# A change to a kernel

A Trainium2 kernel in raw Bass. Each change is traced through the code before it is run; then its result is given, and at the end why.

## The inputs

The reference program's inputs, by name, type and shape:

~~~text
x: float32 [4, 256, 256]
itok_BxS_13_99985: int32 [4, 256]
ctx_2048: float32 [4, 256, 256]
itok_BxS_0_1023: int32 [4, 256]
mask_BxSx4224_bf0: bool [4, 256, 528]
L0_ffn_gate_w: float32 [256, 768]
L0_ffn_up_w: float32 [256, 768]
L0_ffn_down_w: float32 [768, 256]
L0_ffn_gate_scale: float32 [768]
L0_ffn_up_scale: float32 [768]
L0_ffn_down_scale: float32 [256]
L1_ffn_w1: float32 [704, 256]
L1_ffn_w2: float32 [256, 704]
L1_ffn_w3: float32 [704, 256]
L2_xattn_wq: float32 [256, 256]
L2_xattn_wk: float32 [256, 256]
L2_xattn_wv: float32 [256, 256]
L2_xattn_wo: float32 [256, 256]
L2_ffn_gate_w: float32 [1024, 256]
L2_ffn_gate_b: float32 [1024]
L2_ffn_val_w: float32 [1024, 256]
L2_ffn_val_b: float32 [1024]
L2_ffn_out_w: float32 [256, 1024]
L2_ffn_out_b: float32 [256]
L3_xattn_W_kvc: float32 [256, 64]
L3_xattn_W_dq: float32 [256, 96]
L3_xattn_W_uq: float32 [96, 2048]
L3_xattn_W_qr: float32 [96, 1024]
L3_xattn_W_uk: float32 [64, 2048]
L3_xattn_W_kr: float32 [64, 64]
L3_xattn_W_uv: float32 [64, 2048]
L3_xattn_W_o: float32 [2048, 256]
L3_ffn_gate_w: float32 [256, 64]
L3_ffn_gate_proj_w: float32 [64, 256, 96]
L3_ffn_up_proj_w: float32 [64, 256, 96]
L3_ffn_down_proj_w: float32 [64, 96, 256]
~~~

## The kernel

This version passes the check below. Parts that the changes do not touch are left out, as marked.

~~~python
from contextlib import ExitStack
import numpy as np
import concourse.bass as bass
from concourse import mybir
F32 = mybir.dt.float32
F32R = mybir.dt.float32r
BF16 = mybir.dt.bfloat16
F16 = mybir.dt.float16
FP8 = mybir.dt.float8e4
I32 = mybir.dt.int32
U32 = mybir.dt.uint32
ALU = mybir.AluOpType
# ... lines 13 to 16 left out
D = 256
# ... lines 18 to 23 left out
CAP = 192
FIRST, LAST = 4, 62
# ... lines 26 to 42 left out
        self.sem, self.base = sem, base
    def at(self, n):
        return self.sem, self.base + n
# ... lines 46 to 60 left out
        self.nc, self.at = nc, at
# ... lines 62 to 73 left out
NW, NX, NY, AHEAD = 12, 6, 8, 1
def memory(nc, ctx, m):
    m.B = [ctx.enter_context(nc.psum_tensor(f"bank{i}", [P, 512], F32)) for i in range(8)]
# ... lines 77 to 83 left out
    m.ident, m.ones, m.before = [a(n, [P, P]) for n in ("ident", "ones", "before")]
# ... lines 85 to 180 left out
    a.at = al.at
# ... lines 182 to 253 left out
    m.sg7 = [a(f"sg7{i}", [96, 512]) for i in range(3)]
    m.h7 = [a(f"h7{i}", [96, 512]) for i in range(3)]
    m.h7h, m.h7l = [[a(f"h7{n}{i}", [96, 512], F32R) for i in range(3)] for n in "hl"]
    assert a.at == rest + NW * 5120 + 12 * 2048
    m.xe7 = a("xe7", [P, NX, 3, ROW])
    m.x7h, m.x7l = [[a(f"x7{n}{i}", [P, 2, 2 * CAP], F32R) for i in range(3)] for n in "hl"]
# ... lines 260 to 298 left out
def mm3(T, out, lh, ll, rh, rl, first, last, **kw):
    T.matmul(out, lh, rh, start=first, stop=False, **kw)
    T.matmul(out, lh, rl, start=False, stop=False, **kw)
    return T.matmul(out, ll, rh, start=False, stop=last, **kw)
# ... lines 303 to 307 left out
class Norm:
# ... lines 309 to 317 left out
        V, m = self.nc.vector, self.m
# ... lines 319 to 323 left out
        V, m = self.nc.vector, self.m
# ... lines 325 to 328 left out
        G, m = self.nc.gpsimd, self.m
# ... lines 330 to 333 left out
        V, m = self.nc.vector, self.m
# ... lines 335 to 341 left out
        G, m = self.nc.gpsimd, self.m
# ... lines 343 to 347 left out
        A, m = self.nc.scalar, self.m
# ... lines 349 to 353 left out
        G, m = self.nc.gpsimd, self.m
# ... lines 355 to 362 left out
    def tensor_turn(self, g):
        T, m = self.nc.tensor, self.m
        T.wait_ge(*self.applied(g))
        if g >= 2:
            T.wait_ge(*self.htl.at(g - 1))
        for c in range(2):
            for j in range(2):
                i = T.transpose(m.B[g % 2][:, c * 256 + j * 128:c * 256 + j * 128 + 128],
                                m.HN[:, 2 * g + j, c * 128:c * 128 + 128], m.ident[:])
        i.then_inc(self.tr.sem, 1)
    def scalar_high(self, g):
        A, m = self.nc.scalar, self.m
# ... lines 375 to 377 left out
    def vector_low(self, g):
        V, m = self.nc.vector, self.m
        w = slice(256 * g, 256 * g + 256)
        V.wait_ge(*self.hth.at(g + 1))
        V.tensor_tensor(m.HTl[:, :, w], m.B[g % 2][:].rearrange("p (c n) -> p c n", c=2),
                        m.HTh[:, :, w].bitcast(F32), ALU.subtract).then_inc(self.htl.sem, 1)
# ... lines 384 to 391 left out
def begin(nc, io, m, sig):
# ... lines 393 to 400 left out
        S = nc.sync
# ... lines 402 to 420 left out
    def gpsimd():
        G, c = nc.gpsimd, m.const
        G.memset(m.ident[:], 0.0).then_inc(c.sem, 1)
        G.wait_ge(*c.at(1))
        G.affine_select(out=m.ident[:], in_=m.ident[:], compare_op=ALU.not_equal, fill=1.0, base=0,
                        pattern=[[-1, P]], channel_multiplier=1).then_inc(c.sem, 1)
# ... lines 427 to 433 left out
        G.affine_select(out=m.before[:], in_=m.ones[:], compare_op=ALU.is_ge, fill=0.0, base=-1,
                        pattern=[[1, P]], channel_multiplier=-1).then_inc(c.sem, 1)
# ... lines 436 to 440 left out
        G.tensor_copy(m.identb[:], m.ident[:]).then_inc(c.sem, 1)
        G.wait_ge(*c.at(14))
    return {"sync": sync, "gpsimd": gpsimd}
def l0x(nc, io, m, sig):
    T, V, A, G, B = nc.tensor, nc.vector, nc.scalar, nc.gpsimd, m.B
# ... lines 446 to 449 left out
    up, gate, hid, hidh, hidl, down = [sig(n, c) for n, c in (
# ... lines 451 to 488 left out
    def tensor_up(n):
        T.wait_ge(*norm.htl.at(2 * n + 2))
        T.wait_ge(*m.ctl.at(1))
        for f in range(2):
# ... lines 493 to 496 left out
            i.then_inc(up.sem, 1)
    def few_bank(e):
        return B[2 + e // 2][:, e % 2 * 256:e % 2 * 256 + 256].rearrange("p (f n) -> p f n", f=2)
    def tensor_up_few(part):
        if part == 0:
            T.wait_ge(*rowl.at(1))
            T.wait_ge(*hid.at(2))
# ... lines 504 to 521 left out
    def tensor_down(n):
        T.wait_ge(*hidl.at(2 * n + 2))
        if n == 0:
            T.wait_ge(*norm.htl.at(4))
        for j in range(2):
            b = 4 * n + j
            for i2 in range(2):
                q = (2 * j + i2) * 128
                for f in range(2):
                    i = mm3(T, B[b][:, i2 * 256:i2 * 256 + 256], m.u0h[n][:, f, q:q + 128], m.u0l[n][:, f, q:q + 128],
                            m.CTh[:, 3, f, :], m.CTl[:, 3, f, :], f == 0, f == 1)
            i.then_inc(down.sem, 1)
# ... lines 534 to 573 left out
    def scalar_gate(n):
        for f in range(2):
            A.wait_ge(*up.at(2 * n + f + 1))
            if n:
                A.wait_ge(*hid.at(f + 1))
            A.activation(m.sl[f][:], B[2 + 2 * n + f][:], ACT.Silu).then_inc(gate.sem, 1)
    def scalar_high(n):
        for f in range(2):
            A.wait_ge(*hid.at(2 * n + f + 1))
# ... lines 583 to 587 left out
    def scalar_gate_few(part):
        A.wait_ge(*upc.at(part + 1))
        A.activation(m.slc[:, part_of(part)], few_banks(part), ACT.Silu).then_inc(gatec.sem, 1)
# ... lines 591 to 658 left out
    def vector_hidden(n):
        for f in range(2):
            V.wait_ge(*gate.at(2 * n + f + 1))
            V.tensor_tensor(m.u0[n][:, f, :], B[2 + 2 * n + f][:], m.sl[f][:], ALU.mult).then_inc(hid.sem, 1)
# ... lines 663 to 769 left out
def l0x_wide(nc, io, m, sig):
    T, V, A, G, B = nc.tensor, nc.vector, nc.scalar, nc.gpsimd, m.B
# ... lines 772 to 775 left out
    up, gate, hid, hidh, hidl, down = [sig(n, 16) for n in ("up", "gate", "hid", "hid_hi", "hid_lo", "down")]
# ... lines 777 to 781 left out
    def tensor_up(k):
# ... lines 783 to 787 left out
        for f in range(2):
# ... lines 789 to 792 left out
            i.then_inc(up.sem, 1)
    def tensor_down(k):
        n, e = divmod(k, 4)
        T.wait_ge(*hidl.at(2 * k + 2))
        for j in range(2):
            b = (0, 1, 6, 7)[(2 * k + j) % 4]
            if k == 0:
                T.wait_ge(*norm.htl.at(3 + j))
            if k == 6:
                T.wait_ge(*nxt.htl.at(1 + j))
            for i2 in range(2):
                q = (2 * j + i2) * 128
                for f in range(2):
                    i = mm3(T, B[b][:, i2 * 256:i2 * 256 + 256], m.u0h[k % 2][:, f, q:q + 128],
                            m.u0l[k % 2][:, f, q:q + 128], m.CTh[:, e, f, :], m.CTl[:, e, f, :], f == 0, f == 1)
            i.then_inc(down.sem, 1)
# ... lines 809 to 825 left out
    def scalar():
# ... lines 827 to 833 left out
        for k in range(8):
            for f in range(2):
                A.wait_ge(*up.at(2 * k + f + 1))
                A.activation(m.sl[f][:], B[bank(k, f)][:], ACT.Silu).then_inc(gate.sem, 1)
                A.wait_ge(*hid.at(2 * k + f + 1))
# ... lines 839 to 879 left out
    def vector():
# ... lines 881 to 895 left out
        for k in range(9):
# ... lines 897 to 907 left out
            if k < 8:
                for f in range(2):
                    V.wait_ge(*gate.at(2 * k + f + 1))
                    V.tensor_tensor(m.u0[k % 2][:, f, :], B[bank(k, f)][:], m.sl[f][:],
                                    ALU.mult).then_inc(hid.sem, 1)
# ... lines 913 to 939 left out
def l0f(nc, io, m, sig):
    T, V, A, G, S, B = nc.tensor, nc.vector, nc.scalar, nc.gpsimd, nc.sync, m.B
# ... lines 942 to 947 left out
    up, gate, hid, hidh, hidl = [sig(n, 12) for n in ("up", "gate", "hid", "hid_hi", "hid_lo")]
# ... lines 949 to 952 left out
    before = m.l0x_over
# ... lines 954 to 968 left out
    def tensor_up(k):
# ... lines 970 to 975 left out
        if k >= 2:
            T.wait_ge(*hid.at(k - 1))
        c6 = slice(i6 * 128, i6 * 128 + 128)
        w = slice(n * 512, n * 512 + 512)
        for bank, wt in ((bg, gwv), (bu, uwv)):
# ... lines 981 to 984 left out
        i.then_inc(up.sem, 1)
    def tensor_down(q):
        n, f = divmod(q, 6)
        T.wait_ge(*hidl.at(q + 1))
        if q == 0:
            T.wait_ge(*norm.htl.at(4))
        if q == 6:
            T.wait_ge(*scaled.at(4))
        for i in range(4):
            c = slice(i * 128, i * 128 + 128)
            T.matmul(B[down_bank[i]][:, 0:256], m.hh[:, q % 4, c], dwv[:, f, :], start=(f == 0), stop=False)
            r = T.matmul(B[down_bank[i]][:, 0:256], m.hl[:, q % 4, c], dwv[:, f, :], start=False, stop=(f == 5))
            if f == 5:
                r.then_inc(down.sem, 1)
        if f < 5:
            r.then_inc(part.sem, 1)
# ... lines 1001 to 1012 left out
    def scalar():
        A.wait_ge(*m.ld_scale.at(48))
        A.wait_ge(*m.ld_ctx.at(16))
        for k in range(12):
            A.wait_ge(*up.at(k + 1))
            A.activation(m.sg0[k % 2][:], B[2 + 2 * (k % 2)][:], ACT.Silu,
                         scale=m.gs[:, k % 6:k % 6 + 1]).then_inc(gate.sem, 1)
# ... lines 1020 to 1023 left out
            A.wait_ge(*hid.at(k + 1))
# ... lines 1025 to 1032 left out
    def vector():
        V.wait_ge(*m.ld_scale.at(48))
        for k in range(12):
# ... lines 1036 to 1039 left out
            V.wait_ge(*gate.at(k + 1))
            if k >= 3:
                V.wait_ge(*hidl.at(k - 2))
            V.scalar_tensor_tensor(m.hf[k % 3][:], B[3 + 2 * (k % 2)][:], m.us[:, k % 6:k % 6 + 1],
                                   m.sg0[k % 2][:], ALU.mult, ALU.mult).then_inc(hid.sem, 1)
# ... lines 1045 to 1082 left out
def l1x(nc, io, m, sig):
    T, V, A, G, S, B = nc.tensor, nc.vector, nc.scalar, nc.gpsimd, nc.sync, m.B
    norm, prev = m.next_norm, m.xfinal
# ... lines 1086 to 1099 left out
    def sync():
        S.wait_ge(*prev(NT - 1))
# ... lines 1102 to 1106 left out
        for s in range(2):
            half = slice(64 * s, 64 * s + 64)
            S.dma_start(m.cosa[half, :], io["cosa"][half, s, :]).then_inc(m.tabld.sem, 16)
# ... lines 1110 to 1177 left out
    def tensor_turn(k):
        t, heads = pair(k)
        for i in heads:
            T.wait_ge(*ex.at(2 * k + i % 2 + 1))
            if k >= 1:
                T.wait_ge(*pt.at(2 * k + i % 2 - 1))
            for nn in range(2):
                for mc in range(2):
                    ins = T.transpose(B[4 + i % 2][:, nn * 256 + mc * 128:nn * 256 + mc * 128 + 128],
                                      m.p2[2 * (k % 3) + i % 2][:, mc, nn * 128:nn * 128 + 128], m.ident[:])
            ins.then_inc(tr.sem, 1)
# ... lines 1189 to 1337 left out
def bitffn(nc, io, m, sig, f, hid, names, kidx, missing, bias, beside):
    T, V, A, G, S, B = nc.tensor, nc.vector, nc.scalar, nc.gpsimd, nc.sync, m.B
    nh, nk = hid // 2, (hid + 127) // 128
    norm, prev = m.next_norm, m.xfinal
# ... lines 1342 to 1348 left out
    xq, xt, xqt, dm = [sig(n, NT) for n in ("x_quant", "x_quant_T", "x_quant_T_sbuf", "down")]
    hmx, hmc, hrc, dh, hq, ht, hqt = [sig(n, NT) for n in (
        "h_max", "h_clip", "h_recip", "h_scale", "h_quant", "h_quant_T", "h_quant_T_sbuf")]
    up, gate, hd = [sig(n, 2 * NT) for n in ("up", "gate", "hid_p" if bias else "hid")]
# ... lines 1353 to 1355 left out
    def sync():
        S.wait_ge(*prev(NT - 1))
        beside["sync"]()
    def tensor_up(t, halves=(0, 1)):
# ... lines 1360 to 1364 left out
        for c2 in halves:
# ... lines 1366 to 1375 left out
            r.then_inc(up.sem, 1)
    def tensor_turn_x(t):
# ... lines 1378 to 1388 left out
        xl = low_half(f.xf[t % 3][:], D)
        for c in range(2):
            i = T.transpose(pb[:, c * 128:c * 128 + 128], xl[:, c * 128:c * 128 + 128], m.identb[:])
        i.then_inc(xt.sem, 1)
# ... lines 1393 to 1401 left out
    def tensor_down(t):
        T.wait_ge(*hqt.at(t + 1))
        if t == 0 and bias:
            T.wait_ge(*m.latents_read)
        if t:
            T.wait_ge(*x.at(t))
        for c in range(nk):
            k = min(128, hid - 128 * c)
            i = T.matmul(B[7][:, 0:D], f.hqt[t % 2][0:k, c, :], wd[0:k, c, :], start=(c == 0), stop=(c == nk - 1))
        i.then_inc(dm.sem, 1)
# ... lines 1412 to 1429 left out
    def scalar_gate(t):
        if t % 2 == 0:
            A.wait_ge(*dg.at(t // 2 + 1))
        for c2 in range(2):
            A.wait_ge(*up.at(2 * t + c2 + 1))
            A.activation(f.sg[c2][:], B[2 + 2 * c2][:, 0:nh], ACT.Silu, scale=f.dg[:, t:t + 1]).then_inc(gate.sem, 1)
    def scalar_turned_x(t):
        A.wait_ge(*xt.at(t + 1))
# ... lines 1438 to 1450 left out
    def scalar_round_x(t):
        A.wait_ge(*rc.at(t // 2 + 1))
        if t >= 3:
            A.wait_ge(*xt.at(t - 2))
# ... lines 1455 to 1484 left out
    def vector_up(t):
# ... lines 1486 to 1489 left out
        for c2 in range(2):
            w = slice(c2 * nh, c2 * nh + nh)
            V.wait_ge(*gate.at(2 * t + c2 + 1))
# ... lines 1493 to 1578 left out
def l2x(nc, io, m, sig):
    T, V, A, G, S, B = nc.tensor, nc.vector, nc.scalar, nc.gpsimd, nc.sync, m.B
    norm, prev = m.next_norm, m.xfinal
# ... lines 1582 to 1644 left out
    def tensor_turn(k):
        b = 2 + k % 2
        T.wait_ge(*ex.at(k + 1))
        if k >= 2:
            T.wait_ge(*ptl.at(k - 1))
        else:
            T.wait_ge(*pjl.at(9 + k))
        for c in range(4):
            i = T.transpose(B[b][:, c * 128:c * 128 + 128], m.p4[k % 2][:, c * 128:c * 128 + 128], m.ident[:])
        i.then_inc(tr.sem, 1)
    def tensor_out(g):
# ... lines 1656 to 1659 left out
        for dc in range(2):
            d = slice(dc * 128, dc * 128 + 128)
            for c in range(4):
                vh = m.CNh[:, 2 * g + c, d] if c < 2 else m.vnh[:, 2 * g + c - 2, d]
                vl = m.CNl[:, 2 * g + c, d] if c < 2 else m.vnl[:, 2 * g + c - 2, d]
                i = mm3(T, B[b][:, dc * 256:dc * 256 + 256], vh, vl, m.pt4h[g % 2][:, c, :], m.pt4l[g % 2][:, c, :],
                        c == 0, c == 3)
        i.then_inc(pv.sem, 1)
    def tensor_y(g):
        b = 6 + g % 2
        T.wait_ge(*ol.at(g + 1))
        for j in range(2):
            for dc in range(2):
                i = mm3(T, B[b][:, j * 256:j * 256 + 256], m.ot4h[g % 2][:, dc, j * 128:j * 128 + 128],
# ... lines 1674 to 1696 left out
    def scalar():
# ... lines 1698 to 1704 left out
        for k in range(NT + 3):
# ... lines 1706 to 1709 left out
            if 1 <= k < NT + 1:
                q = k - 1
                g, j = divmod(q, 2)
# ... lines 1713 to 1729 left out
    def vector():
        ffn = m.ahead[1024]
        norm.vector_rest(prev)
        for i, src, hi, lo in projected():
            if i == 2:
                norm.vector_low(3)
            V.wait_ge(*pjh.at(i + 1))
            V.tensor_tensor(lo, src, hi.bitcast(F32), ALU.subtract).then_inc(pjl.sem, 1)
        for k in range(NT + 3):
# ... lines 1739 to 1748 left out
            if 1 <= k < NT + 1:
                q = k - 1
                g, j = divmod(q, 2)
# ... lines 1752 to 1773 left out
    def sync():
        S.wait_ge(*prev(NT - 1))
# ... lines 1776 to 1787 left out
    A, G = nc.scalar, nc.gpsimd
# ... lines 1789 to 1807 left out
        V, m, seg = self.nc.vector, self.m, self.seg
# ... lines 1809 to 1815 left out
def keys(nc, io, m, sig):
    T, V, A, G, S, B = nc.tensor, nc.vector, nc.scalar, nc.gpsimd, nc.sync, m.B
# ... lines 1818 to 1840 left out
    def tensor(k):
        if k == 3:
            T.wait_ge(*m.w6l.at(1))
            for c in range(2):
                i = mm3(T, B[1][:], m.kvch[:, c, :], m.kvcl[:, c, :], m.CTh[:, :, c, near], m.CTl[:, :, c, near],
# ... lines 1846 to 1853 left out
        if k == 9:
            T.wait_ge(*turned.at(2))
            for t in range(4):
                i = T.transpose(B[1][:, t * 64:t * 64 + 64], m.KL[low, t * NEAR:t * NEAR + NEAR], m.ident[low, low])
# ... lines 1858 to 1909 left out
def keys_wide(nc, io, m, sig):
    T, V, A, G, S, B = nc.tensor, nc.vector, nc.scalar, nc.gpsimd, nc.sync, m.B
# ... lines 1912 to 1927 left out
    def half(n):
# ... lines 1929 to 1945 left out
    def tensor(k):
        for n in range(2 if k == 3 else 0):
            if n == 0:
                T.wait_ge(*m.w6l.at(1))
            for c in range(2):
                i = mm3(T, B[lat_bank[n]][:], m.kvch[:, c, :], m.kvcl[:, c, :], m.CTh[:, 2 * n:2 * n + 2, c, :],
                        m.CTl[:, 2 * n:2 * n + 2, c, :], c == 0, c == 1)
            i.then_inc(lat.sem, 1)
        if 5 <= k < 9:
            n, j = divmod(k - 5, 2)
# ... lines 1956 to 1960 left out
            mm3(T, B[1][:], m.krh[:, j, :], m.krl[:, j, :], m.KBh[low, half(n)], m.KBl[low, half(n)],
# ... lines 1962 to 1978 left out
    def scalar(k):
# ... lines 1980 to 1988 left out
        for n in range(2 if k == 4 else 0):
            A.wait_ge(*lat.at(n + 1))
            for hi, _, r in latents:
                A.copy(hi[r, half(n)], B[lat_bank[n]][r, :]).then_inc(kvh.sem, 1)
        if k in (8, 10):
            n = k // 2 - 4
            A.wait_ge(*added.at(n + 1))
            for hi, _, r in turning:
                A.copy(hi[r, half(n)], m.tk[2 * n][r, :]).then_inc(roph.sem, 1)
    def vector(k):
        if k == 3:
            seg.vector()
        for n in range(2 if k == 5 else 0):
            V.wait_ge(*kvh.at(2 * n + 2))
            for hi, lo, r in latents:
                V.tensor_tensor(lo[r, half(n)], B[lat_bank[n]][r, :], hi[r, half(n)].bitcast(F32), ALU.subtract).then_inc(kvl.sem, 1)
        if 6 <= k < 10:
            n, j = divmod(k - 6, 2)
# ... lines 2007 to 2014 left out
        if k in (9, 11):
            n = (k - 9) // 2
            V.wait_ge(*roph.at(2 * n + 2))
            for hi, lo, r in turning:
                V.tensor_tensor(lo[r, half(n)], m.tk[2 * n][r, :], hi[r, half(n)].bitcast(F32),
# ... lines 2020 to 2024 left out
    def gpsimd(k):
        if k == 4:
            G.tensor_copy(m.identr[:], m.ident[0:64, 0:64]).then_inc(unit.sem, 1)
# ... lines 2028 to 2037 left out
def l3p(nc, io, m, sig):
    T, V, A, G, B = nc.tensor, nc.vector, nc.scalar, nc.gpsimd, m.B
    norm, prev = m.next_norm, m.xfinal
# ... lines 2041 to 2048 left out
    def absorbed(half, s):
        src = B[2 + half][0:96, :].rearrange("p (a b m) -> p a b m", b=2, m=64)[:, :, s, :]
        r, c = slice(4 * half, 4 * half + 4), slice(64 * s, 64 * s + 64)
        return src, by2h[:, r, 1, c], by2l[:, r, 1, c]
    def tensor_absorb(half):
        for q in range(8):
            hd = 8 * half + q
            i = T.matmul(B[2 + half][0:96, q * 64:q * 64 + 64], m.uq[:, hd, :], m.uk[:, hd, :], start=True, stop=True)
# ... lines 2057 to 2069 left out
    def tensor_compress(n):
        w = slice(n * 512, n * 512 + 512)
        T.wait_ge(*norm.htl.at(2 * n + 2))
        for c in range(2):
            i = mm3(T, B[6 + n][0:96, :], m.dqh[:, c, :], m.dql[:, c, :], m.HTh[:, c, w], m.HTl[:, c, w],
# ... lines 2075 to 2093 left out
    def scalar():
        A.copy(by2h[:, :, 0, :], qr2).then_inc(qrh.sem, 1)
        for half in range(2):
            A.wait_ge(*ab.at(half + 1))
            for s in range(2):
                src, hi, _ = absorbed(half, s)
# ... lines 2100 to 2112 left out
    def vector_absorbed(half):
        for s in range(2):
            src, hi, lo = absorbed(half, s)
            V.wait_ge(*abh.at(2 * half + 2))
            V.tensor_tensor(lo, src, hi.bitcast(F32), ALU.subtract).then_inc(abl.sem, 1)
    def vector():
        norm.vector_stats(7, prev(7))
# ... lines 2120 to 2124 left out
        norm.vector_low(2)
        norm.vector_low(3)
# ... lines 2127 to 2136 left out
def l3p_wide(nc, io, m, sig):
    T, V, A, G, B = nc.tensor, nc.vector, nc.scalar, nc.gpsimd, m.B
    norm, prev = m.next_norm, m.xfinal
# ... lines 2140 to 2148 left out
    def absorbed(half, s):
        src = B[2 + half][0:96, :].rearrange("p (a b m) -> p a b m", b=2, m=64)[:, :, s, :]
        r, c = slice(4 * half, 4 * half + 4), slice(64 * s, 64 * s + 64)
        return src, by2h[:, r, 1, c], by2l[:, r, 1, c]
    def tensor_absorb(half):
        for q in range(8):
            hd = 8 * half + q
            i = T.matmul(B[2 + half][0:96, q * 64:q * 64 + 64], m.uq[:, hd, :], m.uk[:, hd, :], start=True, stop=True)
# ... lines 2157 to 2169 left out
    def tensor_compress(n):
        w = slice(n * 512, n * 512 + 512)
        T.wait_ge(*norm.htl.at(2 * n + 2))
        for c in range(2):
            i = mm3(T, B[6 + n][0:96, :], m.dqh[:, c, :], m.dql[:, c, :], m.HTh[:, c, w], m.HTl[:, c, w],
# ... lines 2175 to 2192 left out
    def scalar():
        A.copy(by2h[:, :, 0, :], qr2).then_inc(qrh.sem, 1)
        for half in range(2):
            A.wait_ge(*ab.at(half + 1))
            for s in range(2):
                src, hi, _ = absorbed(half, s)
# ... lines 2199 to 2216 left out
    def vector_absorbed(half):
        for s in range(2):
            src, hi, lo = absorbed(half, s)
            V.wait_ge(*abh.at(2 * half + 2))
            V.tensor_tensor(lo, src, hi.bitcast(F32), ALU.subtract).then_inc(abl.sem, 1)
    def vector():
        norm.vector_stats(7, prev(7))
# ... lines 2224 to 2228 left out
        norm.vector_low(2)
        norm.vector_low(3)
# ... lines 2231 to 2235 left out
        m.first_query["vector_low"]()
# ... lines 2237 to 2245 left out
def l3x(nc, io, m, sig):
    T, V, A, G, B = nc.tensor, nc.vector, nc.scalar, nc.gpsimd, m.B
# ... lines 2248 to 2250 left out
    m.next_norm = Norm(nc, m, sig, rows=m.row7[:, :, 0:D])
    r, w7 = m.router, m.weights = Router(nc, io, m, sig), Weights(nc, io, m, sig)
    done = m.xfinal
    bank = B[5]
# ... lines 2255 to 2267 left out
    def sync():
        S = nc.sync
# ... lines 2270 to 2273 left out
        for i in range(8):
            S.dma_start(m.buf_out[1024 * i:1024 * i + 1024, :].rearrange("(p r) n -> p r n", r=8),
                        m.zt[:, 0:D].unsqueeze(1).to_broadcast([P, 8, D])).then_inc(m.cleared.sem, 16)
    def tensor_query(k):
        g, p = divmod(k, 8)
# ... lines 2279 to 2286 left out
        mm3(T, B[0][:, 0:256], m.QWh[:, 2 * p, :], m.QWl[:, 2 * p, :], m.qch[:, w], m.qcl[:, w], True, True)
        mm3(T, B[0][:, 256:512], m.QSh[:, c], m.QSl[:, c], m.qch[:, w], m.qcl[:, w], True, True).then_inc(qp.sem, 1)
        if k:
            T.wait_ge(*qlh.at(k))
        mm3(T, B[1][:, 0:256], m.QWh[:, 2 * p + 1, :], m.QWl[:, 2 * p + 1, :], m.qch[:, w], m.qcl[:, w], True,
# ... lines 2292 to 2308 left out
    def tensor_turn(k):
        T.wait_ge(*(pn.at(k + 1) if k < OWN else pnv.at(k + 1 - OWN)))
        if k >= 1:
            T.wait_ge(*pt.at(k))
        for i in range(4):
            r = T.transpose(B[4][:, i * 128:i * 128 + 128], m.p6n[k % 5][:, i, :], m.ident[:])
        r.then_inc(tr.sem, 1)
# ... lines 2316 to 2325 left out
    def tensor_y(k):
        g, p = divmod(k, 8)
# ... lines 2328 to 2410 left out
    def vector():
        for k in range(74):
# ... lines 2413 to 2428 left out
            if k >= 26:
# ... lines 2430 to 2442 left out
                if ago == 15:
                    r.vector_low(g)
# ... lines 2445 to 2453 left out
    def gpsimd():
        r.gpsimd_small()
        for k in range(74):
# ... lines 2457 to 2467 left out
            if k >= 26:
# ... lines 2469 to 2473 left out
                elif g:
                    r.gpsimd_scatters(g - 1, ago + 3)
    return {"tensor": tensor, "scalar": scalar, "vector": vector, "gpsimd": gpsimd, "sync": sync}
def l3x_wide(nc, io, m, sig):
    T, V, A, G, B = nc.tensor, nc.vector, nc.scalar, nc.gpsimd, m.B
# ... lines 2479 to 2481 left out
    m.next_norm = Norm(nc, m, sig, rows=m.row7[:, :, 0:D])
    r, w7 = m.router, m.weights = Router(nc, io, m, sig), Weights(nc, io, m, sig)
    done = m.xfinal
    bank = B[0]
# ... lines 2486 to 2498 left out
    def sync():
        S = nc.sync
# ... lines 2501 to 2504 left out
        for i in range(8):
            S.dma_start(m.buf_out[1024 * i:1024 * i + 1024, :].rearrange("(p r) n -> p r n", r=8),
                        m.zt[:, 0:D].unsqueeze(1).to_broadcast([P, 8, D])).then_inc(m.cleared.sem, 16)
    def tensor_query(k):
        g, p = divmod(k, 8)
# ... lines 2510 to 2525 left out
        mm3(T, B[0][:, 0:256], m.QWh[:, 2 * p, :], m.QWl[:, 2 * p, :], m.qch[:, w], m.qcl[:, w], True, True)
        mm3(T, B[0][:, 256:512], m.QSh[:, c], m.QSl[:, c], m.qch[:, w], m.qcl[:, w], True, True).then_inc(qp.sem, 1)
        if k:
            T.wait_ge(*qll.at(k))
        mm3(T, B[1][:, 0:256], m.QWh[:, 2 * p + 1, :], m.QWl[:, 2 * p + 1, :], m.qch[:, w], m.qcl[:, w], True,
# ... lines 2531 to 2552 left out
    def tensor_turn(k2):
        b, j = 4 + k2 % 2, k2 % 5
        T.wait_ge(*pn.at(k2 + 1))
        if k2 >= 2:
            T.wait_ge(*pt.at(k2 - 1))
        for s in range(2):
            for c in range(2):
                i = T.transpose(B[b][:, s * 256 + c * 128:s * 256 + c * 128 + 128],
                                m.p6[j][:, s, c * 128:c * 128 + 128], m.ident[:])
        i.then_inc(tr.sem, 1)
# ... lines 2563 to 2574 left out
    def tensor_y(k):
        g, p = divmod(k, 8)
# ... lines 2577 to 2579 left out
        for q in range(2):
            c = slice(q * 128, q * 128 + 128)
            i = mm3(T, B[7][:, q * 256:q * 256 + 256], m.op6h[k % 2][:, c], m.op6l[k % 2][:, c], m.Bwh[:, p, :],
# ... lines 2583 to 2656 left out
    m.first_query = {"tensor": lambda: tensor_query(0), "scalar": lambda: scalar_query(0),
                     "vector": lambda: vector_query(0), "vector_low": lambda: vector_query_low(0)}
# ... lines 2659 to 2666 left out
    def vector():
        for k in range(74):
# ... lines 2669 to 2694 left out
            if k >= 26:
# ... lines 2696 to 2706 left out
                if ago == 13:
                    r.vector_low(g)
# ... lines 2709 to 2715 left out
    def gpsimd():
        r.gpsimd_small()
        for k in range(74):
# ... lines 2719 to 2729 left out
            if k >= 26:
# ... lines 2731 to 2735 left out
                elif g and ago < 11:
                    r.gpsimd_scatters(g - 1, ago + 5)
    return {"tensor": tensor, "scalar": scalar, "vector": vector, "gpsimd": gpsimd, "sync": sync}
class Weights:
# ... lines 2740 to 2755 left out
        S, m = self.nc.sync, self.m
# ... lines 2757 to 2760 left out
        A, m = self.nc.scalar, self.m
        A.wait_ge(*self.ld[e % 8].at(16 * (e // 8 + 1)))
        A.copy(self.high(e)[:], self.whole(e)).then_inc(self.hi.sem, 1)
    def vector_low(self, e):
        V = self.nc.vector
        V.wait_ge(*self.hi.at(e + 1))
        V.tensor_tensor(self.low(e)[:], self.whole(e), self.high(e)[:].bitcast(F32),
                        ALU.subtract).then_inc(self.lo_v.sem, 1)
    def gpsimd_low(self, e):
        G = self.nc.gpsimd
# ... lines 2771 to 2773 left out
class Router:
# ... lines 2775 to 2789 left out
        S, m = self.nc.sync, self.m
# ... lines 2791 to 2793 left out
        G, m = self.nc.gpsimd, self.m
        G.tensor_copy(m.oneb[:], m.ones[:]).then_inc(self.small.sem, 1)
        G.tensor_copy(m.beforeb[:], m.before[:]).then_inc(self.small.sem, 1)
    def gpsimd_places(self):
        G, m, c = self.nc.gpsimd, self.m, self.places
        G.tensor_copy(m.row7[:, :, BASE:ROW], m.place[:].unsqueeze(2).to_broadcast([P, NT, ROW - BASE])).then_inc(
            c.sem, 1)
        G.iota(m.my7i[:], pattern=[[2 * CAP, (LAST - FIRST) // 2], [P, 3]], base=expert(FIRST) * CAP + 1,
# ... lines 2802 to 2810 left out
    def tensor_turn(self, g, bank):
        T, m = self.nc.tensor, self.m
        T.wait_ge(*self.norm.hn.at(2 * g + 2))
        for c in range(2):
            for j in range(2):
                i = T.transpose(bank[:, c * 256 + j * 128:c * 256 + j * 128 + 128],
                                m.row7[:, 2 * g + j, c * 128:c * 128 + 128], m.ident[:])
        i.then_inc(self.norm.tr.sem, 1)
    def scalar_turned(self, g, bank):
        A, m = self.nc.scalar, self.m
# ... lines 2821 to 2824 left out
        A, m = self.nc.scalar, self.m
# ... lines 2826 to 2828 left out
    def vector_low(self, g):
        V, m = self.nc.vector, self.m
        w = slice(256 * g, 256 * g + 256)
        V.wait_ge(*self.norm.hth.at(g + 1))
        V.tensor_tensor(m.HTl[:, :, w], m.hT32[:, :, w], m.HTh[:, :, w].bitcast(F32), ALU.subtract).then_inc(
            self.norm.htl.sem, 1)
    def tensor_logits(self, g, bank):
        T, m = self.nc.tensor, self.m
# ... lines 2837 to 2846 left out
        V, m, p = self.nc.vector, self.m, slice(2 * g, 2 * g + 2)
# ... lines 2848 to 2860 left out
        T, m = self.nc.tensor, self.m
# ... lines 2862 to 2873 left out
        T, m = self.nc.tensor, self.m
# ... lines 2875 to 2882 left out
        V, m, p = self.nc.vector, self.m, slice(2 * g, 2 * g + 2)
# ... lines 2884 to 2892 left out
        V, m, c = self.nc.vector, self.m, self.si
# ... lines 2894 to 2907 left out
        G, m = self.nc.gpsimd, self.m
# ... lines 2909 to 2918 left out
        G.indirect_dma_start(out=m.buf_in, out_offset=bass.IndirectOffsetOnAxis(ap=m.si7[:, t, j:j + 1], axis=0),
                             in_=m.row7[:, t, :], in_offset=None).then_inc(m.scattered.sem, 16)
# ... lines 2921 to 2924 left out
        A, m = self.nc.scalar, self.m
# ... lines 2926 to 2929 left out
        V, m = self.nc.vector, self.m
# ... lines 2931 to 2940 left out
        V, m = self.nc.vector, self.m
# ... lines 2942 to 2951 left out
        V, m, p = self.nc.vector, self.m, slice(2 * g, 2 * g + 2)
# ... lines 2953 to 2959 left out
    def vector_fit(self, bank):
        V, m = self.nc.vector, self.m
# ... lines 2962 to 2964 left out
        V.tensor_scalar(m.fit7[:], m.top7[:], float(CAP), None, ALU.is_le).then_inc(m.fit.sem, 1)
class Dense:
    def __init__(self, nc, m, sig, runs, others=0):
        self.nc, self.m = nc, m
        self.up, self.gate, self.hid, self.hidh, self.hidl = [sig(n, runs + others) for n in (
            "up", "gate", "hid", "hid_hi", "hid_lo")]
# ... lines 2971 to 2975 left out
    def tensor_up(self, i, e, n, part, at=None):
        T, m = self.nc.tensor, self.m
# ... lines 2978 to 2980 left out
        wh, wl = m.weights.high(e), m.weights.low(e)
        for c in range(2):
            col = slice(192 * part + 96 * c, 192 * part + 96 * c + 96)
            r = mm3(T, m.B[self.up_banks(i)[part]][0:96, :], wh[:, col], wl[:, col], m.HTh[:, c, w], m.HTl[:, c, w],
                    c == 0, c == 1)
        if part:
            r.then_inc(self.up.sem, 1)
# ... lines 2988 to 2990 left out
    def scalar_gate(self, i, at):
        A, m, n = self.nc.scalar, self.m, i % 2
        A.wait_ge(*self.up.at(at + 1))
        A.activation(m.sg7[n][:], m.B[self.up_banks(i)[0]][0:96, :], ACT.Silu).then_inc(self.gate.sem, 1)
    def scalar_high(self, i, at):
        A, m, n = self.nc.scalar, self.m, i % 2
        A.wait_ge(*self.hid.at(at + 1))
        A.copy(m.h7h[n][:], m.h7[n][:]).then_inc(self.hidh.sem, 1)
    def vector(self, i, at):
        self.vector_hidden(i, at)
        self.vector_low(i, at)
    def vector_hidden(self, i, at):
        V, m, n = self.nc.vector, self.m, i % 2
        V.wait_ge(*self.gate.at(at + 1))
        V.tensor_tensor(m.h7[n][:], m.B[self.up_banks(i)[1]][0:96, :], m.sg7[n][:], ALU.mult).then_inc(self.hid.sem, 1)
    def vector_low(self, i, at):
        V, m, n = self.nc.vector, self.m, i % 2
        V.wait_ge(*self.hidh.at(at + 1))
        V.tensor_tensor(m.h7l[n][:], m.h7[n][:], m.h7h[n][:].bitcast(F32), ALU.subtract).then_inc(self.hidl.sem, 1)
    def tensor_down(self, i, e, at, bank_free):
        T, m, n = self.nc.tensor, self.m, i % 2
        wh, wl = m.weights.high(e), m.weights.low(e)
        T.wait_ge(*self.hidl.at(at + 1))
        for j in range(2):
            if bank_free[j]:
                T.wait_ge(*bank_free[j])
            for i2 in range(2):
                c = slice((2 * j + i2) * 128, (2 * j + i2) * 128 + 128)
                r = mm3(T, m.B[self.down_bank(i, j)][:, i2 * 256:i2 * 256 + 256], m.h7h[n][:, c], m.h7l[n][:, c],
                        wh[0:96, 384:640], wl[0:96, 384:640], True, True)
            r.then_inc(self.down.sem, 1)
    def vector_add(self, i, e, n, downs, x, before):
        V, m = self.nc.vector, self.m
# ... lines 3024 to 3031 left out
def head(nc, io, m, sig):
    T, V, A, G, S, B = nc.tensor, nc.vector, nc.scalar, nc.gpsimd, nc.sync, m.B
    r, w7, prev, norm = m.router, m.weights, m.xfinal, m.next_norm
# ... lines 3035 to 3038 left out
    bank = B[6]
# ... lines 3040 to 3091 left out
    def vector():
        r.vector_stats(3, prev)
        r.norm.vector_apply(3)
        for i in range(nd + 1):
# ... lines 3096 to 3099 left out
            if i < nd:
                dense.vector_low(i, i)
# ... lines 3102 to 3106 left out
            if i == 2:
                r.vector_own(7)
                r.vector_row_weights(7)
                r.vector_low(3)
# ... lines 3111 to 3119 left out
            if 3 <= i < 3 + LOWS:
                w7.vector_low(FIRST + i - 3)
    def pace(n):
        k = n // 2 - 3
        if m.slots_used and n % 2 == 0 and k >= 0:
            if k < 2 or k % 2:
                G.wait_ge(*dense.up.at(min(nd, k + 1 if k < 2 else (k + 3) // 2)))
# ... lines 3127 to 3135 left out
def few(nc, io, m, sig):
    T, V, A, G, S, B = nc.tensor, nc.vector, nc.scalar, nc.gpsimd, nc.sync, m.B
    w7, prev, last = m.weights, m.x, m.xlast
    ns, nl = LAST - FIRST, 2 * (E7 - LAST)
    batches, chunks = -(-ns // 4), 3 * ns // 2
    gap = sig("zero_columns", 6)
    dense = Dense(nc, m, sig, nl, ns)
    up, gate, hid, hidh, hidl, down = dense.up, dense.gate, dense.hid, dense.hidh, dense.hidl, dense.down
    xld = [sig(f"load{8 + s}" if s < 4 else f"ld_rows{s}", 16 * -(-ns // (2 * NX))) for s in range(NX)]
    xt, xh, xl, ye = [sig(n, c) for n, c in (
        ("normed_T", ns), ("normed_T_hi", ns), ("normed_T_lo", ns), ("rows_out_sbuf", chunks))]
# ... lines 3147 to 3158 left out
    def rows(buf, e):
        return buf[e * CAP:e * CAP + 2 * CAP, :].rearrange("(p r) n -> p r n", r=3)
    def part(s):
        n = s % 6
        return n // 2, (slice(0, CAP), slice(512 - CAP, 512))[n % 2]
    def rows_load(j):
        if j >= NX:
            S.wait_ge(*xt.at(2 * (j - NX) + 2))
            S.wait_ge(*meta.at(5 * ((j - NX) // 2) + 5))
        S.dma_start(m.xe7[:, j % NX], rows(m.buf_in, expert(FIRST + 2 * j))).then_inc(xld[j % NX].sem, 16)
    def sync():
# ... lines 3170 to 3172 left out
        for k in range(ns + 2):
            if k % 2 == 0 and k // 2 + AHEAD < ns // 2:
# ... lines 3175 to 3179 left out
        for n in (3, 2, 1, 0):
            if n == 3:
                S.wait_ge(*xt.at(ns))
                S.wait_ge(*meta.at(5 * batches))
            if n == 2:
                S.wait_ge(*up.at(ns))
            if n == 1:
                S.wait_ge(*down.at(ns))
            landed(chunks - 1 - 3 * n)
            S.dma_start(m.rw7[n][:], m.buf_out[2048 * n:2048 * n + 2048, :].rearrange(
                "(p t j) n -> p t j n", t=NT, j=2)).then_inc(rld[n].sem, 16)
        S.wait_ge(*xg.at(2))
        S.dma_start(io["out"][:, by_gpsimd, :], m.X[:, by_gpsimd, :]).then_inc(out.sem, 16)
        S.wait_ge(*x.at(4 * nl + 2))
        S.dma_start(io["out"][:, 4:6, :], m.X[:, 4:6, :]).then_inc(out.sem, 16)
        S.wait_ge(*xs.at(1))
        S.dma_start(io["out"][:, by_tensor, :], m.X[:, by_tensor, :]).then_inc(out.sem, 16)
# ... lines 3197 to 3225 stand in the diff
        n, w = part(s)
        T.wait_ge(*hidl.at(s + 1))
        if s >= 2:
            T.wait_ge(*ye.at(q - 2))
        else:
            T.wait_ge(*gap.at(6))
        for i in range(2):
            c = slice(s % 2 * 256 + i * 128, s % 2 * 256 + i * 128 + 128)
            shared = s % 2 != i
            d = mm3(T, out_bank(q + i), m.h7h[n][:, c], m.h7l[n][:, c], wh[0:96, 384:640], wl[0:96, 384:640],
# ... lines 3236 to 3250 stand in the diff
                    dense.tensor_up(k, LAST + k // 2, k % 2, half)
            if k >= 1:
                q = k - 1
                g = [2 * q + j - 3 for j in range(2)]
                dense.tensor_down(q, LAST + q // 2, ns + q, [
                    x.at(2 * b + 2) if b >= 0 else ye.at(chunks) for b in g])
        for n in (3, 2, 1):
            tensor_sum(n)
        T.wait_ge(*dense_done(1))
        T.matmul(B[6][:], m.ident[:], m.X[:, by_tensor, :], start=False, stop=False)
        tensor_sum(0)
    def tensor_sum(n):
        T.wait_ge(*rld[n].at(16))
        if n == 3:
            T.wait_ge(*ye.at(chunks))
        for j in range(2):
            i = T.matmul(B[6][:], m.ident[:], m.rw7[n][:, by_tensor, j, :], start=(n == 3 and j == 0),
                         stop=(n == 0 and j == 1))
        if n == 0:
            i.then_inc(summed.sem, 1)
# ... lines 3271 to 3281 stand in the diff
        if s % 2 == 0:
            A.wait_ge(*meta.at(5 * (j // 2) + 4))
        for q in (3 * j,) if s % 2 == 0 else (3 * j + 1, 3 * j + 2):
            if q >= NY:
                A.wait_ge(*ysc[q % NY].at(16 * (q // NY)))
            A.activation(m.ye7[q % NY][:], out_bank(q), ACT.Copy, scale=m.wd7[:, 0, q:q + 1]).then_inc(ye.sem, 1)
    def scalar_hidden(s):
        n, w = part(s)
# ... lines 3290 to 3304 stand in the diff
        for k in range(nl):
            dense.scalar(k, ns + k)
        A.wait_ge(*summed.at(1))
        A.copy(m.X[:, by_tensor, :], B[6][:].rearrange("p (t n) -> p t n", t=2)).then_inc(xs.sem, 1)
# ... lines 3309 to 3315 stand in the diff
        V.wait_ge(*hidh.at(s + 1))
        V.tensor_tensor(m.h7l[n][:, w], m.h7[n][:, w], m.h7h[n][:, w].bitcast(F32), ALU.subtract).then_inc(hidl.sem, 1)
    def vector_meta(n):
        b, step = divmod(n, 4)
        n = min(2, ns // 2 - 2 * b)
        at = slice(2 * b % NX, 2 * b % NX + n)
        q = slice(6 * b, 6 * b + 3 * n)
        o = m.own7[b % 2][:, 0:3 * n, :]
        v = m.pick7[b % 2][:, :, 0:3 * n, :]
        if step == 0:
            V.wait_ge(*xt.at(4 * b + 2 * n))
            V.tensor_tensor(o, m.xe7[:, at, :, S8:W8].rearrange("p e r j -> p (e r) j"),
                            m.my7[:, 2 * b:2 * b + n, :].rearrange("p e r -> p (e r)").unsqueeze(2).to_broadcast(
                                [P, 3 * n, 8]), ALU.is_equal).then_inc(meta.sem, 1)
        if step == 1:
            V.wait_ge(*meta.at(5 * b + 1))
            V.tensor_tensor(v[:, 0], o, m.xe7[:, at, :, W8:BASE].rearrange("p e r j -> p (e r) j"),
                            ALU.mult).then_inc(meta.sem, 1)
            V.tensor_tensor(v[:, 1], o, m.rank7[:].unsqueeze(1).to_broadcast([P, 3 * n, 8]),
                            ALU.mult).then_inc(meta.sem, 1)
        if step == 2:
            V.wait_ge(*meta.at(5 * b + 3))
            V.reduce_sum(m.wd7[:, :, q], v, AX.X).then_inc(meta.sem, 1)
        if step == 3:
            V.wait_ge(*meta.at(5 * b + 4))
            V.tensor_tensor(m.di7[:, q], m.wd7[:, 1, q], m.xe7[:, at, :, BASE].rearrange("p e r -> p (e r)"),
                            ALU.add).then_inc(meta.sem, 1)
# ... lines 3343 to 3349 stand in the diff
        V.wait_ge(*rld[n].at(16))
        V.tensor_tensor(r[:, by_vector, 0, :], r[:, by_vector, 0, :], r[:, by_vector, 1, :],
                        ALU.add).then_inc(red.sem, 1)
        if n in (1, 2):
            V.wait_ge(*red.at(6 - 2 * n))
            V.tensor_tensor(had[:, by_vector, 0, :], had[:, by_vector, 0, :], r[:, by_vector, 0, :],
# ... lines 3356 to 3373 stand in the diff
            if k >= 1:
                q = k - 1
                dense.vector_add(q, LAST + q // 2, q % 2, ns + 2 * q, x, lambda t: 4 * (q - 2) + t % 4 + 1 if q >= 2 else 0)
            if k >= 2:
                vector_sum(nl + 1 - k)
        V.wait_ge(*red.at(5))
        V.wait_ge(*dense_done(7))
        V.tensor_tensor(m.X[:, by_vector, :], m.X[:, by_vector, :], m.rw7[3][:, by_vector, 0, :],
# ... lines 3382 to 3387 left out
    def gpsimd():
        G.wait_ge(*prev.at(8 * FIRST))
        for n in range(3):
            for to in (m.h7h[n], m.h7l[n]):
                G.memset(to[:, CAP:512 - CAP].bitcast(F32), 0.0).then_inc(gap.sem, 1)
        G.wait_ge(*m.cleared.at(16 * 8))
        for q in range(chunks):
            if q % 6 == 0:
                G.wait_ge(*meta.at(5 * (q // 6) + 5))
# ... lines 3397 to 3405 stand in the diff
                oob_is_err=False).then_inc(ysc[q % NY].sem, 16)
        for n in (3, 2, 1):
            gpsimd_sum(n)
        G.wait_ge(*redg.at(5))
        G.wait_ge(*dense_done(3))
        G.tensor_tensor(m.X[:, by_gpsimd, :], m.X[:, by_gpsimd, :], m.rw7[3][:, by_gpsimd, 0, :],
                        ALU.add).then_inc(xg.sem, 1)
# ... lines 3413 to 3427 left out
def every(nc, io, m, sig):
    T, V, A, G, S = nc.tensor, nc.vector, nc.scalar, nc.gpsimd, nc.sync
    w7, prev, last = m.weights, m.x, m.xlast
# ... lines 3431 to 3455 left out
    def vector():
        V.wait_ge(*prev.at(8 * FIRST))
        for e in range(FIRST + LOWS, FIRST + 8):
            w7.vector_low(e)
        for k in range(runs + 1):
            if k < runs:
                dense.vector(k, k)
            if k % 2 and FIRST + 8 + k // 2 < E7:
                w7.vector_low(FIRST + 8 + k // 2)
# ... lines 3465 to 3477 left out
    for engine in (nc.scalar, nc.gpsimd, nc.tensor, nc.sync, nc.vector):
# ... lines 3479 to 3503 left out
        S = nc.sync
# ... lines 3505 to 3524 left out
    for engine in ("sync", "gpsimd", "tensor", "scalar", "vector"):
# ... lines 3526 to 3528 left out
def tables():
    half = 32
    inv = (1.0 / (np.float32(10000.0) ** (np.arange(half, dtype=np.float32) / np.float32(half)))).astype(np.float32)
# ... lines 3532 to 3539 left out
def layouts(i):
# ... lines 3541 to 3545 left out
    z["x"] = a["x"].reshape(NT, P, D).transpose(1, 0, 2)
    c = a["ctx_2048"]
    z["ctx"] = c.reshape(NT, P, D).transpose(1, 0, 2)
    z["ctxT"] = c.transpose(2, 0, 1).reshape(2, P, 4, D).transpose(1, 2, 0, 3)
# ... lines 3550 to 3557 left out
    z["w2"] = rows(np.concatenate([a["L1_ffn_w2"].T, np.zeros((64, D), np.float32)], 0))
# ... lines 3559 to 3574 left out
    z["w6_o"] = a["L3_xattn_W_o"].reshape(16, P, D).transpose(1, 0, 2)
    z["rg"] = a["L3_ffn_gate_w"].reshape(2, P, 64).transpose(1, 0, 2)
    gp = a["L3_ffn_gate_proj_w"].reshape(64, 2, P, 96).transpose(0, 2, 1, 3).reshape(64, P, 192)
    up = a["L3_ffn_up_proj_w"].reshape(64, 2, P, 96).transpose(0, 2, 1, 3).reshape(64, P, 192)
    dn = np.concatenate([a["L3_ffn_down_proj_w"], np.zeros((64, 32, D), np.float32)], 1)
    z["w7"] = np.concatenate([gp, up, dn], 2)
    z["base"] = np.tile(np.arange(E7, dtype=np.float32) * CAP + 1, 2)[None]
# ... lines 3582 to 3584 left out
def kernel(**inputs):
# ... lines 3586 to 3592 left out
    io["out"] = nc.dram_tensor("out_0", (P, NT, D), F32, kind="ExternalOutput").ap()
# ... lines 3594 to 3596 left out
    return o.transpose(1, 0, 2).reshape(4, 256, D)
~~~

## The check

Each version is built for the chip and then run in the instruction-level simulator with its race detector on. The run must end, and the outputs must be finite and agree with the reference within bounds. A version can fail by a data race, a semaphore race, a deadlock, NaN or inf, wrong values, a read of memory that it has not written, or a refusal by the build. The simulator fills memory that was never written with NaN and refuses most reads of bytes that still belong to an earlier tile. The race detector takes semaphore waits and drains, with what follows from them, as order. Queue order serves between TensorE's matmuls and transposes, except in the row-tile case below; on another engine it does not order a compute instruction's write after an earlier compute instruction's read, whatever the distance. It also counts as data races, when nothing orders them, two engines on one PSUM bank and 32-partition quadrant, reads included; two matmuls from different row tiles of one tiling mode into one bank and quadrant; and two Pool instructions in which different Q7 cores both read or both write the same 16 partitions, the cores being counted from each operand's start partition. A wait on an engine's compute instruction covers its earlier compute instructions. Most reads of SBUF or PSUM bytes last written under another tensor's name are refused, padding included.

## Change 1, to the kernel above

~~~diff
--- before.py
+++ after.py
@@ -3197,29 +3197,35 @@
         S.wait_ge(*x.at(4 * nl + 3))
         S.dma_start(io["out"][:, 6:8, :], m.X[:, 6:8, :]).then_inc(out.sem, 16)
         S.wait_ge(*out.at(16 * 4))
+    def turn_bank(s):
+        return B[(0, 1, 7)[s % 3]]
+    def up_bank(s):
+        return B[(2, 3, 6)[s % 3]][0:96, :]
     def tensor_turn(s):
         j, c = divmod(s, 2)
         T.wait_ge(*xld[j % NX].at(16 * (j // NX + 1)))
-        if s >= 2:
-            T.wait_ge(*xl.at(s - 1))
+        if s == 2:
+            T.wait_ge(*prev.at(8 * FIRST))
+        if s >= 3:
+            T.wait_ge(*xl.at(s - 2))
         for r in range(3):
-            i = T.transpose(B[c][:, r * 128:r * 128 + 128], m.xe7[:, j % NX, r, c * 128:c * 128 + 128], m.ident[:])
+            i = T.transpose(turn_bank(s)[:, r * 128:r * 128 + 128], m.xe7[:, j % NX, r, c * 128:c * 128 + 128], m.ident[:])
         i.then_inc(xt.sem, 1)
     def tensor_up(s):
         e, j, own = FIRST + s, s // 2, slice(s % 2 * CAP, s % 2 * CAP + CAP)
         wh, wl = w7.high(e), w7.low(e)
         T.wait_ge(*w7.low_done(e))
         T.wait_ge(*xl.at(2 * j + 2))
-        if s >= 2:
-            T.wait_ge(*hid.at(s - 1))
+        if s >= 3:
+            T.wait_ge(*hid.at(s - 2))
         for o in range(2):
             for c in range(2):
                 col = slice(192 * o + 96 * c, 192 * o + 96 * c + 96)
-                r = mm3(T, B[2 + s % 2][0:96, o * CAP:o * CAP + CAP], wh[:, col], wl[:, col],
+                r = mm3(T, up_bank(s)[:, o * CAP:o * CAP + CAP], wh[:, col], wl[:, col],
                         m.x7h[j % 3][:, c, own], m.x7l[j % 3][:, c, own], c == 0, c == 1)
         r.then_inc(up.sem, 1)
     def out_bank(q):
-        return B[4 + q % 4][:, 0:D]
+        return B[4 + q % 4 // 2][:, q % 2 * D:q % 2 * D + D]
     def tensor_down(s):
         e, q = FIRST + s, 3 * (s // 2) + s % 2
         wh, wl = w7.high(e), w7.low(e)
@@ -3236,15 +3242,15 @@
                     not shared or i == 1, not shared or i == 0, skip_group_check=True)
         d.then_inc(down.sem, 1)
     def tensor():
-        for k in range(ns + 11):
+        for k in range(2, ns + 12):
             if 7 <= k < ns + 7:
                 tensor_up(k - 7)
-            if k >= 11:
-                tensor_down(k - 11)
+            if k >= 12:
+                tensor_down(k - 12)
             if k == 5:
                 beat(T, m, B[2][:, 0:128], 6)
-            if 3 <= k < ns + 3:
-                tensor_turn(k - 3)
+            if k < ns + 2:
+                tensor_turn(k - 2)
         for k in range(nl + 1):
             if k < nl:
                 for half in range(2):
@@ -3271,11 +3277,11 @@
     def scalar_gate(s):
         n, w = part(s)
         A.wait_ge(*up.at(s + 1))
-        A.activation(m.sg7[s % 3][:, 0:CAP], B[2 + s % 2][0:96, 0:CAP], ACT.Silu).then_inc(gate.sem, 1)
+        A.activation(m.sg7[s % 3][:, 0:CAP], up_bank(s)[:, 0:CAP], ACT.Silu).then_inc(gate.sem, 1)
     def scalar_turn(s):
         j, c = divmod(s, 2)
         A.wait_ge(*xt.at(s + 1))
-        A.copy(m.x7h[j % 3][:, c, :], B[c][:, 0:2 * CAP]).then_inc(xh.sem, 1)
+        A.copy(m.x7h[j % 3][:, c, :], turn_bank(s)[:, 0:2 * CAP]).then_inc(xh.sem, 1)
     def scalar_out(s):
         j = s // 2
         A.wait_ge(*down.at(s + 1))
@@ -3290,15 +3296,15 @@
         A.wait_ge(*hid.at(s + 1))
         A.copy(m.h7h[n][:, w], m.h7[n][:, w]).then_inc(hidh.sem, 1)
     def scalar():
-        for k in range(ns + 12):
-            if 8 <= k < ns + 8:
-                scalar_gate(k - 8)
-            if 4 <= k < ns + 4:
+        for k in range(4, ns + 13):
+            if 9 <= k < ns + 9:
+                scalar_gate(k - 9)
+            if k < ns + 4:
                 scalar_turn(k - 4)
-            if k >= 12:
-                scalar_out(k - 12)
-            if 9 <= k < ns + 9:
-                scalar_hidden(k - 9)
+            if k >= 13:
+                scalar_out(k - 13)
+            if 10 <= k < ns + 10:
+                scalar_hidden(k - 10)
             e = FIRST + k - 4
             if FIRST + 8 <= e < E7:
                 w7.scalar_high(e)
@@ -3309,7 +3315,7 @@
     def vector_turn(s):
         j, c = divmod(s, 2)
         V.wait_ge(*xh.at(s + 1))
-        V.tensor_tensor(m.x7l[j % 3][:, c, :], B[c][:, 0:2 * CAP], m.x7h[j % 3][:, c, :].bitcast(F32),
+        V.tensor_tensor(m.x7l[j % 3][:, c, :], turn_bank(s)[:, 0:2 * CAP], m.x7h[j % 3][:, c, :].bitcast(F32),
                         ALU.subtract).then_inc(xl.sem, 1)
     def vector_low(s):
         n, w = part(s)
@@ -3343,7 +3349,7 @@
     def vector_gated(s):
         n, w = part(s)
         V.wait_ge(*gate.at(s + 1))
-        V.tensor_tensor(m.h7[n][:, w], B[2 + s % 2][0:96, CAP:2 * CAP], m.sg7[s % 3][:, 0:CAP],
+        V.tensor_tensor(m.h7[n][:, w], up_bank(s)[:, CAP:2 * CAP], m.sg7[s % 3][:, 0:CAP],
                         ALU.mult).then_inc(hid.sem, 1)
     def vector_sum(n):
         r, had = m.rw7[n], m.rw7[3]
@@ -3356,18 +3362,18 @@
                             ALU.add).then_inc(red.sem, 1)
     def vector():
         V.wait_ge(*prev.at(8 * FIRST))
-        for k in range(ns + 10):
-            if 5 <= k < ns + 5:
+        for k in range(5, ns + 11):
+            if k < ns + 5:
                 vector_turn(k - 5)
-            if k >= 10:
-                vector_low(k - 10)
+            if k >= 11:
+                vector_low(k - 11)
             if 7 <= k < 7 + 4 * batches:
                 vector_meta(k - 7)
             e = FIRST + k - 5
             if FIRST + LOWS <= e < E7:
                 w7.vector_low(e)
-            if 8 <= k < ns + 8:
-                vector_gated(k - 8)
+            if 9 <= k < ns + 9:
+                vector_gated(k - 9)
         for k in range(nl + 1):
             if k < nl:
                 dense.vector(k, ns + k)
@@ -3397,9 +3403,9 @@
             G.wait_ge(*ye.at(q + 1))
             j, i = divmod(q, 3)
             if i == 1:
-                G.wait_ge(*up.at(min(ns, 2 * j + 7)))
+                G.wait_ge(*up.at(min(ns, 2 * j + 8)))
             else:
-                G.wait_ge(*xt.at(min(ns, 2 * j + (10 if i == 0 else 11))))
+                G.wait_ge(*xt.at(min(ns, 2 * j + (12 if i == 0 else 13))))
             G.indirect_dma_start(
                 out=m.buf_out, out_offset=bass.IndirectOffsetOnAxis(ap=m.di7[:, q:q + 1], axis=0),
                 in_=m.ye7[q % NY][:], in_offset=None, bounds_check=NONE - 1,
~~~

### Trace

1. Hunks, in order.
   - New helpers: `turn_bank` = B[(0,1,7)[s%3]], `up_bank` = B[(2,3,6)[s%3]][0:96].
   - `tensor_turn`: bank from `turn_bank`; a `prev.at(8 * FIRST)` wait at s == 2; the `xl` wait becomes `xl.at(s - 2)` from s = 3.
   - `tensor_up`: bank from `up_bank`; wait `hid.at(s - 2)` from s = 3.
   - `out_bank(q)`: four banks 4..7 become two, B[4 + q%4//2], half q%2 of 256 columns.
   - `tensor()`: trip k runs up(k-7), down(k-12), turn(k-2).
   - `scalar()`: gate(k-9), turn(k-4), out(k-13), hidden(k-10).
   - `vector()`: turn(k-5), low(k-11), meta(k-7), gated(k-9).
   - gate, turn and gated operands follow the new banks.
   - `gpsimd`: waits become `up` 2j+8 and `xt` 2j+12 or 2j+13.

2. Turn banks. turn(s) reuses the bank of s-3. Its readers are `scalar_turn(s-3)` and `vector_turn(s-3)`; the latter raises `xl` to s-2. The wait `xl.at(s - 2)` covers the Vector read, and that read waited on `xh`, so the Scalar read is covered too. s=3 waits xl 1, s=30 waits 28, s=57 waits 55. For s=2, bank 7 is new and has earlier readers in the preceding stage; `T.wait_ge(*prev.at(8 * FIRST))` stands there. Closed.

3. Up banks. up(s) reuses the bank of s-3, whose last reader is `vector_gated(s-3)`, which makes `hid` s-2. The wait matches, and gated waited on `gate`, so ACT's read is covered as well. Bank 6 first appears at up(2) in trip 9, after the `prev` wait of trip 4. The two column halves (CAP = 192 fp32 each) take 384 columns and run as complete groups one after the other; a start in the second half clears bits only after the first half's groups have finished. Closed.

4. Other reused buffers.
   - x7h slot j%3: `scalar_turn(s)` with s = 2j overwrites what up(2j-5) read, needing `up` 2j-4 = s-4. In the same trip (k = s+4) `scalar_gate(k-9)` waits `up` k-8 = s-4. Exact fit.
   - x7l follows `xh`, so the same order reaches it.
   - sg7 slot s%3: gate(s) waits `up` s+1, and up(s) waited `hid` s-2, which is gated(s-3). Covered.

5. Does sharing a bank between two output chunks break accumulation? In `tensor_down(0)` chunk 0 starts and ends, then chunk 1 starts (i=1, not stopped). `tensor_down(1)` first adds to chunk 1 with start false, and only then starts chunk 2. No start falls in banks 4 or 5 between the two parts of chunk 1. The Trainium skill's PSUM page says a start clears the bits of a whole bank per quadrant, never the data, so chunk 0's finished sum stands when chunk 1 starts. The later pair 4 (s=2 and 3), both parts in bank 4, goes the same way. Values are sound if the accesses are ordered.

6. Are they ordered against ACT's reads? `scalar_out(s)` reads `out_bank(q)`: out(0) reads chunk 0, out(1) reads chunks 1 and 2, out(2) reads chunk 3, out(3) reads 4 and 5. New bank map: chunks 0,1 in bank 4; 2,3 in bank 5; 4,5 in bank 4; 6,7 in bank 5. The printed wait in `tensor_down` was left as it was: `if s >= 2: T.wait_ge(*ye.at(q - 2))`. With four banks, writing chunk q+1 needed chunk q-3 read, which is count q-2. With two chunks per bank more is needed.
   - s=2: q=3, wait `ye` 1, so only chunk 0 has been read. The matmuls write chunk 3 into bank 5, columns 256:512, and chunk 4 into bank 4, columns 0:256. ACT's read of chunk 2 is in bank 5 and its read of chunk 1 in bank 4; these make `ye` 2 and 3.
   - Both cover all 128 partitions, so the same quadrants are hit.

7. Could another wait order out(1) before down(2)?
   - TensorE trip 14 runs up(7), then down(2). up(7) waits `hid.at(5)`, that is gated(4), which needed gate(4). ACT issues gate(4) at the head of its trip 13; out(1) is in ACT trip 14, later.
   - `xl.at(8)` and turn(11)'s `xl.at(9)` reach vector_turn(8), fed by ACT turn(8) in trip 12.
   - `hidl.at(3)` reaches low(2), fed by hidden(2) in ACT trip 12.
   - `w7.low_done(11)`: its body is left out, but expert 11 is below FIRST+8 = 12, so its high half is not made in this ACT loop, and the Vector low copies of this loop come at trip 12 or earlier.
   - `ye.at(1)` covers out(0) only, in ACT trip 13.
   None reaches out(1). Conversely out(1) waits only `down.at(2)`, which precedes down(2), so it is not held after it either. The two accesses are unordered.

8. A middle trip: s=5, q=7, wait `ye` 5, so chunks 0..4 are read. It writes chunk 8 in bank 4 while chunk 5, bank 4, is read by out(3) and makes `ye` 6. up(10) waits `hid` 8, from gate(7) at the head of ACT trip 16; out(3) comes later in that trip. Uncovered again. By contrast s=4, q=6, wait 4, writes chunks 6,7 in bank 5 after 2,3 are read; that one is clean.

9. Deadlock. The ye7 slot of chunk 3j is next used in out(2j+5), ACT trip 2j+18, while gpsimd waits `xt` 2j+12, raised in TensorE trip 2j+13. The `up` 2j+8 wait is raised in trip 2j+14, before its slot's reuse. Row load 6 needs `meta` 5, Vector trip 10, before turn(12) in TensorE trip 14. No cycle appears.

10. Weighing. Banks and counts for turn and up are consistent. The halved output banks keep the old `ye` count, so TensorE writes and ScalarE reads meet on one bank and quadrant with no order, on each run, from s=2 on. The Trainium skill's PSUM page calls this a collision even at disjoint columns. The detector judges by waits, so favourable timing does not help. A PSUM data race is expected.

Verdict before the run: it fails with a data race (chance of passing: 4 in 100).

### Result

The version failed with a data race.

~~~text
PsumBankConflict: PSUM bank conflict (core 0): Activation READ(bank4) and the earlier PE WRITE(bank4) both use PSUM bank 4, partitions 0-31, and nothing orders them: the earlier instruction is PE instruction #3031 and engine Activation is only synchronized with PE instructions through #3013.
Prior Instruction I-8319 :  PE Matmult out=[dt.float32@bank4_set+256:[[512, 128], [1, 256]]] in=[dt.float32r@w7h5_400_set+384:[[640, 96], [1, 256]], dt.float32r@h7l0_442_set+256:[[512, 96], [1, 128]]] start_tensor_calc=False stop_tensor_calc=True tile_size=(128, 128) tile_position=(0, 0) 
Current Instruction I-9938 : ACT Activation wait:S[row_meta]>=4 out=[dt.float32@ye70_452_set:[[256, 128], [1, 256]]] in=[dt.float32@bank4_set:[[512, 128], [1, 256]], 0, dt.float32@wd7_460_set:[[174, 128], [1, 1]], 0] func=ActivationFunctionType.Copy  update:S[rows_out_sbuf]++1
~~~

## Trying a fix

Activation's read of bank4 from column 0 into ye70, waiting for row_meta 4, is `scalar_out(0)`. PE #3031 is the last matmul of `tensor_down(1)` into chunk 1: w7h5, h7l0+256, bank4+256. Activation knows PE through #3013, the end of `tensor_down(0)`; `tensor_turn(10)`, `tensor_up(6)` and chunk 1 add 3 + 12 + 3 = 18. The new `out_bank` joined chunks 0 and 1, and s=1 waits for `gap` but for no `ye` count. Step 6 looked only from s=2, where `ye.at(q - 2)` is also too low. A repair must part each pair's first chunk from the shared one, or order them. Banks 4, 5, 5 part them, so an odd s writes bank 5 only; an even s then needs every older chunk read, count `3 * (s // 2)`. The old map with `ye.at(q)` would also stall odd s.

~~~diff
--- before.py
+++ after.py
@@ -3226,5 +3226,5 @@
         r.then_inc(up.sem, 1)
     def out_bank(q):
-        return B[4 + q % 4 // 2][:, q % 2 * D:q % 2 * D + D]
+        return B[(4, 5, 5)[q % 3]][:, q % 3 // 2 * D:q % 3 // 2 * D + D]
     def tensor_down(s):
         e, q = FIRST + s, 3 * (s // 2) + s % 2
@@ -3233,5 +3233,5 @@
         T.wait_ge(*hidl.at(s + 1))
         if s >= 2:
-            T.wait_ge(*ye.at(q - 2))
+            T.wait_ge(*ye.at(3 * (s // 2)))
         else:
             T.wait_ge(*gap.at(6))
~~~

Even s waits until all earlier pairs are read; odd s writes only bank 5, while ACT may read bank 4. Chunk 3j+2 starts after chunk 3j+1 stops, so no partial sum loses its bits. The new wait reaches ACT's out(s-1) in trip s+12, which needs gate(s+3) and turn(s+8), both fed by PE trip s+10, so no cycle appears. The left-out dense bank choices and weight waits remain the main risk. Chance of passing: 82 in 100.

The patched version passed the check.

The pass confirms that the new bank map with the new count parts or orders these accesses. The map and the count were not tested apart, and the version was not run on a chip. The patch cures the fault and keeps the three turn and three up banks. An even `tensor_down(s)` no longer overlaps `scalar_out(s - 1)`. "needs every older chunk read" holds for its bank 5 half; bank 4 needs only `ye.at(q - 2)`, so that half is held longer.

## Why change 1 failed

The message and the Trainium skill's PSUM page give the rule: two engines on one bank and quadrant collide even at disjoint columns. Before the change `B[4 + q % 4]` gave any four consecutive chunks a bank each, and `ye.at(q - 2)` covered the reuse of a bank, so s=1 needed no `ye` wait. A chip is exposed whenever the two overlap in time (not run).

The trace in hindsight. The mechanism was right, halved output banks without matching waits (step 6), but the pair differs. Step 10's "from s=2 on" is false: the conflict starts at s=1, which has no `ye` wait at all, and step 8 itself found s=4 clean. The pairs of step 6 at s=2 are also unordered by the printed waits, but the message does not show them. In the patched version `tensor_down(2)` waits for `ye` 3, so they are ordered too. Step 7 noted that the body behind `low_done` is unseen; the s=1 failure does not depend on it. The failing run does not test the deadlock check of step 9; the patched version, with the same trips and one stronger wait, ran to its end.

To carry over. When PSUM outputs are packed two to a bank, recheck from the very first trip every write of one half against another engine's read of the other half; a wait that guards reuse of the same columns need not cover it.
